# A change to a kernel

A Trainium2 kernel in raw Bass. Each change is traced through the code before it is run; then its result is given, and at the end why.

## The inputs

From the reference program:

~~~python
kernel_name = 'mk_flamingo_gated_d1_seqx_r8_c1d5ba'
~~~

The reference program's inputs, by name, type and shape:

~~~text
x: float32 [16, 128, 128]
ctx_768: float32 [16, 77, 96]
g_xattn: float32 [1]
g_ffn: float32 [1]
L0_xattn_Wq: float32 [128, 128]
L0_xattn_bq: float32 [128]
L0_xattn_Wkv: float32 [256, 96]
L0_xattn_bkv: float32 [256]
L0_xattn_Wo: float32 [128, 128]
L0_xattn_bo: float32 [128]
L0_ffn_Wg: float32 [4, 128, 4]
L0_ffn_bg: float32 [4, 4]
L0_ffn_W1: float32 [4, 128, 512]
L0_ffn_b1: float32 [4, 512]
L0_ffn_W2: float32 [4, 512, 128]
L0_ffn_b2: float32 [4, 128]
~~~

## The kernel

This version passes the check below. Parts that the changes do not touch are left out, as marked.

~~~python
from contextlib import ExitStack
import concourse.bass as bass
from concourse import mybir
P = 128
F32 = mybir.dt.float32
F32R = mybir.dt.float32r
BF16 = mybir.dt.bfloat16
ALU = mybir.AluOpType
ACT = mybir.ActivationFunctionType
AX = mybir.AxisListType
EPS = 1e-5
def flamingo_gated_block(
    nc: bass.Bass,
    x: bass.AP,
    ctx_in: bass.AP,
    g_xattn: bass.AP,
    g_ffn: bass.AP,
    WqT: bass.AP,
    WkvT: bass.AP,
    WoT: bass.AP,
    columns_in: bass.AP,
    bo: bass.AP,
# ... lines 23 to 27 left out
):
    L, B, D = x.shape
    C, _, M = ctx_in.shape
    ROUNDS, _, E = Wg.shape
    F = W1.shape[2]
    H = 16
    DH = D // H
    SCALE = float(DH) ** -0.5
    HQ = 32 // DH
    NQ = P // 32
    N = B * L
    CH = 512
    NC = N // CH
    TC = CH // P
    NF = F // P
    STEPS = ROUNDS * NC
    HM = HQ * M
    ROUTES = [(i,) for i in range(NC)] + [(i, i + 1) for i in range(NC, STEPS, 2)]
    TP = 2 * TC
    UNITS = STEPS * E
    GATE_OPS = 11
    WIDE_OPS = 10
    assert L == P and D == P and H == HQ * NQ and N % CH == 0 and F == NF * P and B % TC == 0 and NC == 4
    assert M <= P and C <= P and TC * M <= CH and F == CH and NF == 4 and STEPS == B
    KC = 3
    NZ = 2
    PAIRS = NQ // NZ
    HP = NZ * HM
    BLOCKS = -(-HP // P)
# ... lines 57 to 69 left out
    with ExitStack() as stack:
        def sb(name, shape, dt=F32):
            return stack.enter_context(nc.sbuf_tensor(name, shape, dt))
        def sem(name):
            return stack.enter_context(nc.semaphore(name))
        ps = stack.enter_context(nc.psum_tensor("ps", [P, 8, CH], F32))
# ... lines 76 to 79 left out
        before = sb("before", [P, E, E])
        after = sb("after", [P, E, E])
# ... lines 82 to 84 left out
        NCOL = E * NF + E + 3
# ... lines 86 to 122 left out
        x_hi = sb("x_hi", [P, NC, CH], F32R)
        lga = sb("lga", [P, TP, E])
        lg = sb("lg", [P, TP, E])
        beat_ge = sb("beat_ge", [P, TP, E, E])
        beat_gt = sb("beat_gt", [P, TP, E, E])
# ... lines 128 to 137 left out
        def early(name, shape, dt=F32):
            return attention.enter_context(nc.sbuf_tensor(name, shape, dt))
# ... lines 140 to 154 left out
        cw_d = nc.dram_tensor("cw_rows", (2, TP * E, P), F32).ap()
# ... lines 156 to 166 left out
        moe_ld = sem("moe_ld")
        router_ld = sem("router_ld")
        out_st = sem("out_st")
        c_zero = sem("c_zero")
# ... lines 171 to 174 left out
        order_step = sem("order_step")
        order_ready = sem("order_ready")
        headmask_ready = sem("headmask_ready")
        tg_ready = sem("tg_ready")
# ... lines 179 to 212 left out
        x_split = sem("x_split")
        logits_done = sem("logits_done")
        gate_step = sem("gate_step")
        th_done = sem("th_done")
        wgt_done = sem("wgt_done")
        cw_ready = sem("cw_ready")
        cwT_done = sem("cwT_done")
        cwT_moved = sem("cwT_moved")
        cw_st = sem("cw_st")
        cwb_ld = [sem(f"cwb_ld{c}") for c in range(NC)]
        w1_done = sem("w1_done")
        gelu_done = sem("gelu_done")
        hi_done = sem("hi_done")
        lo_done = sem("lo_done")
        y_done = sem("y_done")
        y_read = sem("y_read")
        added = sem("added")
        fin_mm = sem("fin_mm")
        fin_done = sem("fin_done")
        SC = 0
        TB = 4
        YB = 4
        FIN = (6, 7, 6, 7)
        def acc(b):
            return ps[:, 6 + b % 2, :]
        jobs = {}
        last_on = {}
        read_no = {}
        reads_of = {"act": 0, "dve": 0}
        def job(key, reader, bank):
            jobs[key] = (len(jobs), reader, bank, last_on.get(bank))
            last_on[bank] = key
        def reads(key, reader):
            reads_of[reader] += 1
            read_no[key] = reads_of[reader]
        job(("K", 0), "act", 3)
        job(("XN", "a"), "act", 4)
        job(("Q", "a"), "act", 5)
        job(("V", 0), "act", 7)
        job(("XN", "b"), "act", 4)
        job(("Q", "b"), "act", 5)
        job(("XN", "c"), "act", 4)
        job(("K", 1), "dve", 6)
        job(("V", 1), "act", 7)
        job(("Q", "c"), "act", 5)
        job("BO", "dve", 6)
        last_early = dict(last_on)
        XT_AT = (10, 13)
        LG_AT = (13, 15)
        CWT0_AT = 15
        GATE0_SLOT = 15
        ROUTER0_SLOT = 14
        WEIGHTS0_SLOT = 15
        ROUTER1_SLOT = 15
        K_AT = {8: 3}
        V_AT = {10: 3}
        XN_AT = {2: 1, 5: 2, 8: 3}
        Q_AT = {2: 1, 5: 2, 9: 3}
        BUSY = set(XN_AT) | set(Q_AT) | set(XT_AT) | set(LG_AT)
        W_LAG = 0
        GROUPS = (0, 4, 8, 10)
        WD_AT = (1, 1)
        turn = [0]
        def next_job(key, reader):
            job(key, reader, TB + turn[0] % 2)
            turn[0] += 1
        for b in range(B):
            c, r = b // TC + 1, b % TC
            next_job(("PT", b, 2), "act")
            next_job(("PT", b, 1), "act")
            if b in XN_AT:
                next_job(("XN", XN_AT[b]), "act")
            if b in XT_AT:
                next_job(("XT", XT_AT.index(b)), "act")
            if b in LG_AT:
                next_job(("LG", LG_AT.index(b)), "router")
            next_job(("PT", b, 0), "act")
            if b in Q_AT:
                next_job(("Q", Q_AT[b]), "act")
            if b in K_AT:
                next_job(("K", K_AT[b]), "act")
            if b in V_AT:
                next_job(("V", V_AT[b]), "act")
            if b == CWT0_AT:
                next_job(("CWT", 0), "cwT")
            if b == 0:
                job(("V", 2), "dve", 7)
                job(("K", 2), "dve", 6)
                last_early.update({6: ("K", 2), 7: ("V", 2)})
        next_job(("CWT", 1), "cwT")
        next_job(("XT", 2), "act")
        reads(("K", 0), "act")
        reads(("XN", "a"), "act")
        reads(("Q", "a"), "act")
        reads(("XN", "b"), "act")
        reads(("V", 0), "act")
        reads(("Q", "b"), "act")
        reads(("XN", "c"), "act")
# ... lines 311 to 331 left out
        def moved(eng, key):
            reader, n = jobs[key][1], read_no.get(key)
            if reader == "act":
                eng.wait_ge(job_act, n)
            elif reader == "dve":
                eng.wait_ge(job_dve, n)
            elif reader == "router":
                eng.wait_ge(gate_step, GATE_OPS * key[1] + 2)
            else:
                eng.wait_ge(cwT_moved, key[1] + 1)
        def written(eng, key):
            eng.wait_ge(job_mm, jobs[key][0] + 1)
        def bank(key):
            return ps[:, jobs[key][2], :]
        def probs_read(b):
            return max(jobs[("PT", b, g)][0] for g in range(3)) + 1
        LN = [(0, "a"), (0, "b"), (0, "c"), (0, 1), (0, 2), (0, 3), (1, 0), (1, 1), (1, 2), (1, 3)]
        def batches(part):
            if part == "a":
                return range(0, 1)
            if part == "b":
                return range(1, 2)
            if part == "c":
                return range(2, TC)
            return range(TC * part, TC * (part + 1))
        def part_of(b):
            return "a" if b == 0 else "b" if b == 1 else "c" if b < TC else b // TC
        def measured(norm, part):
            return sum(len(batches(p)) for _, p in LN[:LN.index((norm, part)) + 1])
        def columns(part):
            at = batches(part)[0] % TC
            return slice(at * L, (at + len(batches(part))) * L)
        POOL_LN = {0: (0, 1), 4: (0, 2), 6: (0, 3), 10: (1, 0), 11: (1, 1), 15: (1, 2)}
        NORMALISE = {1: 1}
        NORMALISE_P = {4: 2, 7: 3}
        MOMENTS = {3: (0, 2), 5: (0, 3), 8: (1, 0), 10: (1, 1), 15: (1, 2)}
        SPLIT_X = {10: 0, 13: 1}
        def chunks(q):
            return len(ROUTES[q])
        def LG(q):
            return bank(("LG", q))[:, 0:TC * 2 * E]
        def gate_ops(q):
            return GATE_OPS * min(q, 2) + WIDE_OPS * max(0, q - 2)
        def CWT(q):
            return (bank(("CWT", q)) if q < 2 else ps[:, 7, :])[0:chunks(q) * TC * E, 0:P]
        SP_PIECES = 6
        WP = E * F // 8
        W_AT = (5, 6, 7, 8, 9, 10, 12, 13)
        WIDE_AT = {1: 2, 5: 3}
        LOGITS_AT = {2: 2, 6: 3}
        ROUTER_AT = {2: 2, 6: 3}
        GATE_AT = {2: 2, 6: 3}
        WEIGHTS_AT = {3: 2, 7: 3}
        CWT_AT = {5: 2, 8: 3}
        MOVE_AT = {5: 2, 8: 3}
# ... lines 387 to 397 left out
        def _(sp):
# ... lines 399 to 413 left out
            sp.dma_start(bg_row[:, :], bg.rearrange("r e -> (r e)").unsqueeze(0)
                          .to_broadcast([P, ROUNDS * E])).then_inc(router_ld, 16)
            sp.dma_start(wg_in[:, :, :], Wg.rearrange("r h e -> h r e")).then_inc(router_ld, 16)
            def place_v(c):
                moved(sp, ("V", c))
                if c == 0:
                    sp.wait_ge(fill_done, 1)
                if c == 1:
                    sp.wait_ge(refill_done, 1)
                if c >= 2:
                    sp.wait_ge(pv_done, TC * (c - 1))
                for z, j, k, row, row_end, m, m_end in pieces[0:SP_PIECES] if c == 0 else pieces:
                    sp.dma_start(v_st[row:row_end, c % 2, k, z, DH * j:DH * (j + 1), :],
                                 v_sb[m:m_end, c, z, DH * j:DH * (j + 1), :]).then_inc(v_ld[c], 16)
# ... lines 428 to 463 left out
        def _(pool):
# ... lines 465 to 478 left out
            def row_heads_from():
                nc.gpsimd.memset(row_head[:, :, :, :, :], 1.0).then_inc(row_step, 1)
                pool.wait_ge(row_step, 1)
                for z in range(NZ):
                    nc.gpsimd.affine_select(out=row_head[:, z, :, :, :], in_=row_head[:, z, :, :, :],
                                            compare_op=ALU.is_ge, fill=0.0, base=(2 * P - HM) * z,
                                            pattern=[[P, KC], [-M, HQ], [0, DH]],
                                            channel_multiplier=1).then_inc(row_step, 1)
            def row_heads_to():
                pool.wait_ge(row_step, 1 + NZ)
                for z in range(NZ):
                    nc.gpsimd.affine_select(out=row_head[:, z, :, :, :], in_=row_head[:, z, :, :, :],
                                            compare_op=ALU.is_ge, fill=0.0, base=M - 1 - (2 * P - HM) * z,
                                            pattern=[[-P, KC], [M, HQ], [0, DH]],
                                            channel_multiplier=-1).then_inc(row_ready, 1)
            def expert_order():
                nc.gpsimd.memset(wg_w[:, :, :], 0.0).then_inc(zero_done, 1)
                nc.gpsimd.memset(before[:, :, :], 1.0).then_inc(order_step, 1)
                nc.gpsimd.memset(after[:, :, :], 1.0).then_inc(order_step, 1)
                pool.wait_ge(order_step, 2)
                nc.gpsimd.affine_select(out=before[:, :, :], in_=before[:, :, :], compare_op=ALU.is_ge, fill=0.0,
                                        base=-1, pattern=[[1, E], [-1, E]], channel_multiplier=0).then_inc(order_ready, 1)
                nc.gpsimd.affine_select(out=after[:, :, :], in_=after[:, :, :], compare_op=ALU.is_ge, fill=0.0,
                                        base=-1, pattern=[[-1, E], [1, E]], channel_multiplier=0).then_inc(order_ready, 1)
            def rstd_of(norm, c):
                n, tt = LN.index((norm, c)) + 1, slice(batches(c)[0], batches(c)[-1] + 1)
                pool.wait_ge(mv_ready, measured(norm, c))
                nc.gpsimd.tensor_scalar(veps[:, tt], mv[:, tt, 1], EPS, None, ALU.add).then_inc(veps_ready, 1)
                pool.wait_ge(veps_ready, n)
                nc.gpsimd.tensor_tensor(rstd[:, tt], veps[:, tt], minus_half[:, tt], ALU.pow).then_inc(rstd_ready, 1)
            def normalise(c):
                pool.wait_ge(rstd_ready, LN.index((1, c)) + 1)
                written(pool, ("XN", "c" if c == 0 else c))
                for b in range(TC * c, TC * (c + 1)):
                    nc.gpsimd.tensor_scalar(xn[:, b, :], x_sb[:, b, :], mv[:, b, 0:1], rstd[:, b:b + 1],
                                            ALU.subtract, ALU.mult).then_inc(x1n_ready, 1)
            headm = head_mask[:, :].unsqueeze(2).to_broadcast([P, HQ, M])
            def normalise_x(c):
                pool.wait_ge(rstd_ready, LN.index((0, c)) + 1)
                pool.wait_ge(xn_ready, TC * c)
                for b in batches(c):
                    nc.gpsimd.tensor_scalar(xn[:, b, :], x_sb[:, b, :], mv[:, b, 0:1], rstd[:, b:b + 1],
                                            ALU.subtract, ALU.mult).then_inc(xn_ready, 1)
            def stage_k(b):
                s, at = b % 2, slice(b * M, b * M + M)
                moved(pool, ("K", b // TC))
                if b == 1:
                    pool.wait_ge(k_stage, 1)
                if b >= 2:
                    pool.wait_ge(scores_done, b - 1)
                nc.gpsimd.tensor_tensor(k_st[:, s, :].rearrange("p (h m) -> p h m", m=M),
                                        kT[:, at].unsqueeze(1).to_broadcast([P, HQ, M]), headm,
                                        ALU.mult).then_inc(k_stage, 1)
            def add_bias(c):
                if c == 0:
                    moved(pool, "BO")
                pool.wait_ge(xn_ready, TC * (c + 1))
                nc.gpsimd.tensor_tensor(x_sb[:, TC * c:TC * (c + 1), :], x_sb[:, TC * c:TC * (c + 1), :],
                                        bo_row[:, :].unsqueeze(1).to_broadcast([P, TC, D]), ALU.add).then_inc(xadd_done, 1)
            def split_w(p):
                s = slice(p * WP, (p + 1) * WP)
                if p == 0:
                    pool.wait_ge(w_hi, 32)
                    pool.wait_ge(moe_ld, 16 * 2)
                nc.gpsimd.tensor_tensor(w1_lo[:, s], w1_in[:, s], w1_hi[:, s].bitcast(F32),
                                        ALU.subtract).then_inc(w_split, 1)
                nc.gpsimd.tensor_tensor(w2_lo[:, s], w2_in[:, s], w2_hi[:, s].bitcast(F32),
                                        ALU.subtract).then_inc(w_split, 1)
# ... lines 547 to 591 left out
        def _(act):
# ... lines 593 to 598 left out
            def move_v(c):
                written(act, ("V", c))
                nc.scalar.activation(v_sb[:, c, :, :, :],
                                     bank(("V", c))[0:M, :].rearrange("m (b z w) -> m z w b", z=NZ, w=HQ * DH),
                                     ACT.Copy).then_inc(job_act, 1)
            def move_k(c):
                written(act, ("K", c))
                if c == 0:
                    act.wait_ge(cols_ld, 16)
                nc.scalar.activation(kT[:, TC * M * c:TC * M * (c + 1)], bank(("K", c))[:, 0:TC * M],
                                     ACT.Identity, bias=bk_c[:, 0:1]).then_inc(job_act, 1)
            def move_xn(c):
                g, at = batches(c)[0] // TC % 2, columns(c)
                written(act, ("XN", c))
                if c == 2:
                    written(act, ("Q", "c"))
                if c == 3:
                    written(act, ("Q", 1))
                nc.scalar.activation(xnT[:, g, at], bank(("XN", c))[:, at], ACT.Copy).then_inc(job_act, 1)
            def stage_q(c):
                g, at = batches(c)[0] // TC % 2, columns(c)
                written(act, ("Q", c))
                if c == 2 or c == 3:
                    act.wait_ge(scores_done, TC * (c - 1))
                nc.scalar.activation(q_st[:, g, at], bank(("Q", c))[:, at], ACT.Identity,
                                     bias=bq_s[:, 0:1], scale=-SCALE).then_inc(job_act, 1)
            def subtract_most(b):
                if b >= 2:
                    act.wait_ge(job_mm, probs_read(b - 2))
                act.wait_ge(least_done[1], b + 1)
                for h in range(2 * HQ, H):
                    q, j = h // HQ, h % HQ
                    t = nc.scalar.activation(below[:, b % 2, h * M:(h + 1) * M], ps[:, SC + q, j * M:(j + 1) * M],
                                             ACT.Identity, scale=-1.0, bias=least[:, b % 2, h:h + 1])
                t.then_inc(below_done[1], 1)
            def exponentials(b, g):
                written(act, ("PT", b, g))
                if b >= 2:
                    act.wait_ge(pv_done, b - 1)
                lo, hi = GROUPS[g], GROUPS[g + 1]
                nc.scalar.activation(probT[:, b % 2, lo:hi, :],
                                     bank(("PT", b, g))[:, 0:(hi - lo) * L].rearrange("p (c l) -> p c l", l=L),
                                     ACT.Exp).then_inc(job_act, 1)
            def move_cur(c):
                if c < NC - 1:
                    written(act, ("XT", c))
                    nc.scalar.activation(cur[:, CH * c:CH * (c + 1)], bank(("XT", c)), ACT.Copy).then_inc(job_act, 1)
                else:
                    act.wait_ge(xt_done, 1)
                    nc.scalar.activation(cur[:, CH * c:CH * (c + 1)], ps[:, 7, :], ACT.Copy).then_inc(cur_ready, 1)
            def gate(q):
                act.wait_ge(gate_step, gate_ops(q + 1))
                n = chunks(q) * TC
                nc.scalar.activation(th[:, 0:n, :], half_d[:, 0:n, :], ACT.Tanh).then_inc(th_done, 1)
            def move_logits(q):
                act.wait_ge(lgw_done, q - 1)
                if q > 2:
                    act.wait_ge(logits_done, q - 2)
                n = chunks(q)
                nc.scalar.activation(lgs[:, 0:n, :], ps[:, 6, 0:n * P].rearrange("p (s l) -> p s l", s=n),
                                     ACT.Copy).then_inc(lgw_moved, 1)
            def move_cwT(q):
                n = chunks(q) * TC * E
                if q < 2:
                    written(act, ("CWT", q))
                else:
                    act.wait_ge(cwT_done, q - 1)
                if q >= 1:
                    act.wait_ge(cw_st, 16 * q)
                nc.scalar.activation(cwT[0:n, :], CWT(q), ACT.Copy).then_inc(cwT_moved, 1)
            act.wait_ge(cols_ld, 16)
            nc.scalar.activation(bq_s[:, :], cols[:, NCOL - 3:NCOL - 2], ACT.Copy, scale=-SCALE).then_inc(bq_ready, 1)
            act.wait_ge(c_ready, 1)
            nc.scalar.activation(bv_w[:, :], ident[:, :], ACT.Identity, scale=0.0, bias=bv_c[:, 0:1]).then_inc(bv_wide, 1)
            move_k(0)
            move_xn("a")
            act.wait_ge(bq_ready, 1)
            stage_q("a")
            move_xn("b")
            move_v(0)
            stage_q("b")
            move_xn("c")
            subtract_most(0)
            act.wait_ge(gates_ld, 32)
            nc.scalar.activation(tgates[:, :], gates[:, :], ACT.Tanh).then_inc(tg_ready, 1)
            stage_q("c")
            move_v(1)
            for b in range(B):
                c, r = b // TC + 1, b % TC
                exponentials(b, 2)
                if b == GATE0_SLOT:
                    gate(0)
                if b not in BUSY and b + 1 < B:
                    subtract_most(b + 1)
                exponentials(b, 1)
                if b in XT_AT:
                    move_cur(XT_AT.index(b))
                if b == CWT0_AT:
                    move_cwT(0)
                if b in XN_AT:
                    move_xn(XN_AT[b])
                if b in BUSY and b + 1 < B:
                    subtract_most(b + 1)
                if b in Q_AT:
                    stage_q(Q_AT[b])
                exponentials(b, 0)
                if b in V_AT:
                    move_v(V_AT[b])
                if b in K_AT:
                    move_k(K_AT[b])
            gate(1)
            def gelu(u, k):
                act.wait_ge(w1_done, NF * u + k + 1)
                if u >= 1:
                    act.wait_ge(lo_done, NF * (u - 1) + k + 1)
                e = u % E
                nc.scalar.activation(g_sb[:, k, :], ps[:, k, :], ACT.Gelu_apprx_tanh,
                                     bias=b1_c[:, e * NF + k:e * NF + k + 1]).then_inc(gelu_done, 1)
            def high(u, k):
                act.wait_ge(gelu_done, NF * u + k + 1)
                if u >= 2:
                    act.wait_ge(y_done, u - 1)
                nc.scalar.activation(h_hi[:, u % 2, k, :], g_sb[:, k, :], ACT.Copy).then_inc(hi_done, 1)
            def hidden(u):
                gelu(u, 0)
                gelu(u, 1)
                high(u, 0)
                gelu(u, 2)
                high(u, 1)
                gelu(u, 3)
                high(u, 2)
                high(u, 3)
            gelu(0, 0)
            gelu(0, 1)
            high(0, 0)
            gelu(0, 2)
            high(0, 1)
            gelu(0, 3)
            move_cwT(1)
            high(0, 2)
            high(0, 3)
            move_cur(2)
            for u in range(UNITS):
# ... lines 742 to 747 left out
                if u in GATE_AT:
                    gate(GATE_AT[u])
                if u in MOVE_AT:
                    move_cwT(MOVE_AT[u])
        @block.vector
        def _(dve):
            def moments(norm, c):
                if norm == 0:
                    dve.wait_ge(x_first if c == "a" else x_second if c == "b" else x_in[batches(c)[0] // TC], 16)
                else:
                    dve.wait_ge(x1_done, TC * (c + 1))
                for b in batches(c):
                    nc.vector.bn_stats(stats[:, b, :], x_sb[:, b, :]).then_inc(bn_step, 1)
                dve.wait_ge(bn_step, measured(norm, c))
                for b in batches(c):
                    nc.vector.bn_aggr(mv[:, b, :], stats[:, b, :]).then_inc(mv_ready, 1)
            def normalise(c):
                dve.wait_ge(rstd_ready, LN.index((0, c)) + 1)
                for b in batches(c):
                    nc.vector.tensor_scalar(xn[:, b, :], x_sb[:, b, :], mv[:, b, 0:1], rstd[:, b:b + 1],
                                            ALU.subtract, ALU.mult).then_inc(xn_ready, 1)
            def stage_k0():
                moved(dve, ("K", 0))
                dve.wait_ge(headmask_ready, 1)
                headm = head_mask[:, :].unsqueeze(2).to_broadcast([P, HQ, M])
                nc.vector.tensor_tensor(k_st[:, 0, :].rearrange("p (h m) -> p h m", m=M),
                                        kT[:, 0:M].unsqueeze(1).to_broadcast([P, HQ, M]), headm,
                                        ALU.mult).then_inc(k_stage, 1)
            def copy_k(c):
                written(dve, ("K", c))
                nc.vector.tensor_scalar(kT[:, TC * M * c:TC * M * (c + 1)], bank(("K", c))[:, 0:TC * M],
                                        bk_c[:, 0:1], None, ALU.add).then_inc(job_dve, 1)
            def copy_v(c):
                written(dve, ("V", c))
                nc.vector.tensor_copy(v_sb[:, c, :, :, :],
                                      bank(("V", c))[0:M, :].rearrange("m (b z w) -> m z w b", z=NZ, w=HQ * DH)).then_inc(job_dve, 1)
            def smallest(b, half):
                two = slice(2 * half, 2 * half + 2)
                scores = ps[:, SC + 2 * half:SC + 2 * half + 2, 0:HM].rearrange("p q (h m) -> p q h m", m=M)
                dve.wait_ge(scores_done, b + 1)
                if b >= 2 and half == 1:
                    dve.wait_ge(below_done[1], b - 1)
                nc.vector.tensor_reduce(least[:, b % 2, :].rearrange("p (q h) -> p q h", q=NQ)[:, two, :], scores, AX.X,
                                        ALU.min).then_inc(least_done[half], 1)
            def subtract(b):
                scores = ps[:, SC:SC + 2, 0:HM].rearrange("p q (h m) -> p q h m", m=M)
                dve.wait_ge(least_done[0], b + 1)
                if b >= 2:
                    dve.wait_ge(job_mm, probs_read(b - 2))
                nc.vector.tensor_tensor(below[:, b % 2, 0:2 * HM].rearrange("p (q h m) -> p q h m", q=2, m=M),
                                        least[:, b % 2, 0:2 * HQ].rearrange("p (q h) -> p q h", q=2).unsqueeze(3)
                                        .to_broadcast([P, 2, HQ, M]), scores, ALU.subtract).then_inc(below_done[0], 1)
            def normalise_o(b):
                dve.wait_ge(pv_done, b + 1)
                nc.vector.reciprocal(rT_sb[:, :], acc(b)[:, L:2 * L]).then_inc(rec_done, 1)
                dve.wait_ge(rec_done, b + 1)
                if b >= 2:
                    dve.wait_ge(wo_done, b - 1)
                nc.vector.tensor_tensor(oT_sb[:, b % 2, :], acc(b)[:, 0:L], rT_sb[:, :], ALU.mult).then_inc(oT_ready, 1)
            def add_residual(b):
                dve.wait_ge(wo_done, b + 1)
                dve.wait_ge(xadd_done, b // TC + 1)
                nc.vector.scalar_tensor_tensor(out=x1_sb[:, b, :], in0=acc(b)[:, 2 * L:2 * L + D],
                                               scalar=tgates[:, 0:1], in1=x_sb[:, b, :],
                                               op0=ALU.mult, op1=ALU.add).then_inc(x1_done, 1)
            def split_x(i):
                c = i % NC
                if i < NC - 1:
                    moved(dve, ("XT", c))
                elif i == NC - 1:
                    dve.wait_ge(cur_ready, 1)
                else:
                    dve.wait_ge(added, E * (i - NC) + E)
                    dve.wait_ge(w1_done, E * NF * (i - NC + 1))
                cc = cur[:, c * CH:(c + 1) * CH]
                nc.vector.tensor_copy(x_hi[:, c, :], cc).then_inc(x_hi_done, 1)
                dve.wait_ge(x_hi_done, i + 1)
                nc.vector.tensor_tensor(x_lo[:, c, :], cc, x_hi[:, c, :].bitcast(F32),
                                        ALU.subtract).then_inc(x_split, 1)
            def low(u, k):
                dve.wait_ge(hi_done, NF * u + k + 1)
                if u >= 2:
                    dve.wait_ge(y_done, u - 1)
                nc.vector.tensor_tensor(h_lo[:, u % 2, k, :], g_sb[:, k, :],
                                        h_hi[:, u % 2, k, :].bitcast(F32), ALU.subtract).then_inc(lo_done, 1)
            def share(u):
                e, i = u % E, u // E
                dve.wait_ge(y_done, u + 1)
                dve.wait_ge(cwb_ld[i % NC], 16 * (i // NC + 1))
                if u >= 2:
                    dve.wait_ge(added, u - 1)
                nc.vector.scalar_tensor_tensor(out=contrib[:, u % 2, :], in0=ps[:, YB + u % 2, :],
                                               scalar=b2_c[:, e:e + 1], in1=cwb[i % NC][:, e, :],
                                               op0=ALU.add, op1=ALU.mult).then_inc(y_read, 1)
            def add_share(u):
                c = u // E % NC
                cc = cur[:, c * CH:(c + 1) * CH]
                dve.wait_ge(y_read, u + 1)
                if u >= 1:
                    dve.wait_ge(added, u)
                nc.vector.tensor_tensor(cc, cc, contrib[:, u % 2, :], ALU.add).then_inc(added, 1)
            def router(q):
                if q == 0:
                    dve.wait_ge(order_ready, 2)
                t = [gate_ops(q)]
                def step(ins):
                    t[0] = t[0] + 1
                    ins.then_inc(gate_step, 1)
                def settle():
                    dve.wait_ge(gate_step, t[0])
                r = ROUTES[q][0] // NC
                T = chunks(q) * TC
                ts = slice(0, T)
                bgr = bg_row[:, r * E:(r + 1) * E].unsqueeze(1).to_broadcast([P, T, E])
                if q < 2:
                    written(dve, ("LG", q))
                    dve.wait_ge(router_ld, 16 * 2)
                else:
                    dve.wait_ge(logits_done, q - 1)
                if q < 2:
                    lg_v = LG(q).rearrange("p (t n) -> p t n", t=T)
                    step(nc.vector.tensor_tensor(lga[:, ts, :], lg_v[:, :, 0:E], bgr, ALU.add))
                    settle()
                    step(nc.vector.tensor_tensor(lg[:, ts, :], lg_v[:, :, E:2 * E], lga[:, ts, :], ALU.add))
                else:
                    lg_v = ps[:, 6 if q < NC else 7, 0:T * 32].rearrange("p (t w) -> p t w", t=T)
                    step(nc.vector.tensor_tensor(lg[:, ts, :], lg_v[:, :, 0:E], bgr, ALU.add))
                settle()
                other = lg[:, ts, :].unsqueeze(2).to_broadcast([P, T, E, E])
                mine = lg[:, ts, :].unsqueeze(3).to_broadcast([P, T, E, E])
                step(nc.vector.tensor_tensor(beat_ge[:, ts, :, :], other, mine, ALU.is_ge))
                step(nc.vector.tensor_tensor(beat_gt[:, ts, :, :], other, mine, ALU.is_gt))
                settle()
                step(nc.vector.tensor_tensor(beat_ge[:, ts, :, :], beat_ge[:, ts, :, :],
                                             before[:, :, :].unsqueeze(1).to_broadcast([P, T, E, E]), ALU.mult))
                step(nc.vector.tensor_tensor(beat_gt[:, ts, :, :], beat_gt[:, ts, :, :],
                                             after[:, :, :].unsqueeze(1).to_broadcast([P, T, E, E]), ALU.mult))
                settle()
                step(nc.vector.tensor_tensor(beat_ge[:, ts, :, :], beat_ge[:, ts, :, :], beat_gt[:, ts, :, :], ALU.add))
                settle()
                step(nc.vector.tensor_reduce(rank[:, ts, :], beat_ge[:, ts, :, :], AX.X, ALU.add))
                settle()
                step(nc.vector.scalar_tensor_tensor(out=sel_lg[:, ts, :], in0=rank[:, ts, :], scalar=2.0,
                                                    in1=lg[:, ts, :], op0=ALU.is_lt, op1=ALU.mult))
                settle()
                step(nc.vector.tensor_reduce(sel_sum[:, ts], sel_lg[:, ts, :], AX.X, ALU.add))
                settle()
                step(nc.vector.scalar_tensor_tensor(out=half_d[:, ts, :],
                                                    in0=sel_sum[:, ts].unsqueeze(2).to_broadcast([P, T, E]),
                                                    scalar=-0.5, in1=lg[:, ts, :], op0=ALU.mult, op1=ALU.add))
            def of_chunk(q, tile, i):
                if q < NC:
                    return tile[:, 0:TC, :]
                return tile[:, :, :].rearrange("p (t n) e -> p n t e", n=2)[:, i]
            def weights(q):
                dve.wait_ge(th_done, q + 1)
                n = chunks(q) * TC
                nc.vector.tensor_scalar(wgt[:, 0:n, :], th[:, 0:n, :], 0.5, 0.5, ALU.mult,
                                        ALU.add).then_inc(wgt_done, 1)
                dve.wait_ge(wgt_done, q + 1)
                if 1 <= q < 3:
                    written(dve, ("CWT", q - 1))
                if q >= 3:
                    dve.wait_ge(cwT_done, q - 2)
                for i in range(chunks(q)):
                    t = nc.vector.scalar_tensor_tensor(
                        out=cw[:, i, :, :].rearrange("p e t -> p t e"), in0=of_chunk(q, rank, i), scalar=2.0,
                        in1=of_chunk(q, wgt, i), op0=ALU.is_lt, op1=ALU.mult)
                t.then_inc(cw_ready, 1)
            HALF = CH // 2
            HT = TC // 2
            def share_half(h):
                u, e, c = UNITS - 1, E - 1, NC - 1
                at = slice(h * HALF, (h + 1) * HALF)
                dve.wait_ge(y_done, u + 1 + h)
                dve.wait_ge(cwb_ld[c], 16 * ROUNDS)
                dve.wait_ge(added, u - 1)
                nc.vector.scalar_tensor_tensor(out=contrib[:, u % 2, at], in0=ps[:, YB + 1 - h, at],
                                               scalar=b2_c[:, e:e + 1], in1=cwb[c][:, e, at],
                                               op0=ALU.add, op1=ALU.mult).then_inc(y_read, 1)
            def add_half(h):
                u = UNITS - 1
                at = slice((NC - 1) * CH + h * HALF, (NC - 1) * CH + (h + 1) * HALF)
                dve.wait_ge(y_read, u + 1 + h)
                dve.wait_ge(added, u)
                nc.vector.tensor_tensor(cur[:, at], cur[:, at], contrib[:, u % 2, h * HALF:(h + 1) * HALF],
                                        ALU.add).then_inc(added, 1)
            def finish_half(h):
                at = slice(TC * (NC - 1) + HT * h, TC * (NC - 1) + HT * (h + 1))
                dve.wait_ge(fin_mm, NC + h)
                nc.vector.scalar_tensor_tensor(
                    out=out_sb[:, at, :], in0=ps[:, FIN[1 - h], 0:HALF].rearrange("p (b d) -> p b d", b=HT),
                    scalar=tgates[:, 1:2], in1=x1_sb[:, at, :], op0=ALU.mult, op1=ALU.add).then_inc(fin_done, 1)
            def finish(c):
                dve.wait_ge(fin_mm, c + 1)
                nc.vector.scalar_tensor_tensor(
                    out=out_sb[:, TC * c:TC * (c + 1), :], in0=ps[:, FIN[c], :].rearrange("p (b d) -> p b d", b=TC),
                    scalar=tgates[:, 1:2], in1=x1_sb[:, TC * c:TC * (c + 1), :],
                    op0=ALU.mult, op1=ALU.add).then_inc(fin_done, 1)
            nc.vector.memset(v_st[:, 0, :, :, :, :], 0.0).then_inc(fill_done, 1)
            dve.wait_ge(c_ready, 2)
            nc.vector.tensor_reduce(head_mask[:, :], head_at[:, :, :].rearrange("p q h -> p h q"), AX.X,
                                    ALU.add).then_inc(headmask_ready, 1)
            moments(0, "a")
            moments(0, "b")
            normalise("a")
            moments(0, "c")
            stage_k0()
            normalise("b")
            normalise("c")
            smallest(0, 1)
            smallest(0, 0)
            subtract(0)
            dve.wait_ge(cols_ld, 16)
            copy_k(1)
            moments(0, 1)
            for b in range(B):
                c, r = b // TC + 1, b % TC
                if b >= 2:
                    normalise_o(b - 2)
                if b + 1 < B:
                    smallest(b + 1, 1)
                if b >= 3:
                    add_residual(b - 3)
                if b + 1 < B:
                    smallest(b + 1, 0)
                if b + 1 < B:
                    subtract(b + 1)
                if b == WEIGHTS0_SLOT:
                    weights(0)
                if b in MOMENTS:
                    moments(*MOMENTS[b])
                if b in NORMALISE:
                    normalise(NORMALISE[b])
                if b == 0:
                    written(dve, "BO")
                    dve.wait_ge(bo_gated, 1)
                    nc.vector.scalar_tensor_tensor(out=bo_row[:, :], in0=bank("BO")[:, 0:D], scalar=tgates[:, 0:1],
                                                   in1=bo_in[:, :], op0=ALU.mult, op1=ALU.add).then_inc(job_dve, 1)
                    copy_v(2)
                    copy_k(2)
                if b in SPLIT_X:
                    split_x(SPLIT_X[b])
                if b == ROUTER0_SLOT:
                    router(0)
                if b == ROUTER1_SLOT:
                    router(1)
                if b == 2:
                    dve.wait_ge(router_ld, 16 * 2)
                    nc.vector.tensor_copy(wg_s[:, :, 0, :], wg_in[:, :, :]).then_inc(wg_split, 1)
                    dve.wait_ge(wg_split, 1)
                    nc.vector.tensor_tensor(wg_s[:, :, 1, :], wg_in[:, :, :], wg_s[:, :, 0, :].bitcast(F32),
                                            ALU.subtract).then_inc(wg_split, 1)
                    dve.wait_ge(zero_done, 1)
                    nc.vector.tensor_copy(wg_w[:, :, 0:E], wg_in[:, :, :]).then_inc(wg_split, 1)
            normalise_o(B - 2)
            add_residual(B - 3)
            weights(1)
            normalise_o(B - 1)
            low(0, 0)
            low(0, 1)
            split_x(NC - 2)
            low(0, 2)
            low(0, 3)
            add_residual(B - 2)
            for u in range(UNITS):
                i = u // E
                if u + 1 < UNITS:
                    low(u + 1, 0)
                if u >= 1:
                    add_share(u - 1)
                if u == 0:
                    add_residual(B - 1)
                    moments(1, NC - 1)
                if u + 1 < UNITS:
                    low(u + 1, 1)
                if u % E == 0 and E <= u < UNITS - (NC - 1) * E:
                    split_x(i - 1 + NC)
                if u + 1 < UNITS:
                    low(u + 1, 2)
                    low(u + 1, 3)
                if u == 3:
                    split_x(NC - 1)
                if u in ROUTER_AT:
                    router(ROUTER_AT[u])
                if u in WEIGHTS_AT:
                    weights(WEIGHTS_AT[u])
                if u + 1 < UNITS:
                    share(u)
                if u % E == 1 and i > STEPS - NC:
# ... lines 1038 to 1045 left out
        def _(pe):
            mm = nc.tensor.matmul
            tr = nc.tensor.transpose
            def claim(key):
                held = jobs[key][3]
                if held is not None:
                    moved(pe, held)
            def warm(out, n):
                for _ in range(n):
                    mm(out, ident[:, :], ident[:, :], start=True, stop=True)
            pe.wait_ge(c_ready, 1)
            def project_k(c):
                key = ("K", c)
                claim(key)
                pe.wait_ge(ctx_ld[c], 16)
                pe.wait_ge(wkv_ld, 16)
                mm(bank(key)[:, 0:TC * M].rearrange("p (b m) -> p b m", b=TC), wkv_t[:, 0, :],
                   ctxT[:, TC * c:TC * (c + 1), :], start=True, stop=True).then_inc(job_mm, 1)
            def transpose_xn(c):
                key = ("XN", c)
                claim(key)
                pe.wait_ge(xn_ready, batches(c)[-1] + 1)
                for b in batches(c):
                    m = tr(bank(key)[:, b % TC * L:(b % TC + 1) * L], xn[:, b, :], ident[:, :])
                m.then_inc(job_mm, 1)
            def project_q(c):
                key = ("Q", c)
                claim(key)
                moved(pe, ("XN", c))
                g, at = batches(c)[0] // TC % 2, columns(c)
                pe.wait_ge(wq_ld, 16)
                mm(bank(key)[:, at], wq_t[:, :], xnT[:, g, at], start=True, stop=True).then_inc(job_mm, 1)
            def begin_v(c, some):
                key = ("V", c)
                claim(key)
                pe.wait_ge(ctx_ld[c], 16)
                pe.wait_ge(wkv_ld, 16)
                for t in some:
                    m = mm(bank(key)[0:M, t * D:(t + 1) * D], ctxT[:, TC * c + t, :], wkv_t[:, 1, :], start=True, stop=True)
                return m
            def project_v(c):
                begin_v(c, range(TC)).then_inc(job_mm, 1)
            def scores(b):
                c, at = b // TC, slice(b % TC * L, b % TC * L + L)
                moved(pe, ("Q", part_of(b)))
                pe.wait_ge(k_stage, b + 1)
                if b >= 1:
                    pe.wait_ge(below_done[0], b)
                    pe.wait_ge(below_done[1], b)
                for q in range(NQ):
                    rows = slice(32 * q, 32 * q + 32)
                    t = mm(ps[:, SC + q, 0:HM], q_st[rows, c % 2, at], k_st[rows, b % 2, :], start=True, stop=True)
                t.then_inc(scores_done, 1)
            def transpose_probs(b, g):
                key = ("PT", b, g)
                claim(key)
                if GROUPS[g] < BLOCKS:
                    pe.wait_ge(below_done[0], b + 1)
                if GROUPS[g + 1] > BLOCKS:
                    pe.wait_ge(below_done[1], b + 1)
                for k in range(GROUPS[g], GROUPS[g + 1]):
                    n, at = rows_of[k % BLOCKS], k // BLOCKS * HP + k % BLOCKS * P
                    o = (k - GROUPS[g]) * L
                    t = tr(bank(key)[0:n, o:o + L], below[:, b % 2, at:at + n], ident[:, :])
                t.then_inc(job_mm, 1)
            def weigh_values(b):
                c = b // TC
                pe.wait_ge(job_act, max(read_no[("PT", b, g)] for g in range(3)))
                if c == 0:
                    pe.wait_ge(v_ld[c], 16 * SP_PIECES)
                    pe.wait_ge(v_side, 16 * (len(pieces) - SP_PIECES))
                else:
                    pe.wait_ge(v_ld[c], 16 * len(pieces))
                if b == 0:
# ... lines 1120 to 1137 left out
            def project_o(b):
                pe.wait_ge(oT_ready, b + 1)
                mm(acc(b)[:, 2 * L:2 * L + D], oT_sb[:, b % 2, :], wo_t[:, :], start=True, stop=True).then_inc(wo_done, 1)
            def transpose_x(c):
                if c < NC - 1:
                    claim(("XT", c))
                    into = bank(("XT", c))
                else:
                    into = ps[:, 7, :]
                pe.wait_ge(x1n_ready, TC * (c + 1))
                for t in range(TC):
                    m = tr(into[:, t * L:(t + 1) * L], xn[:, TC * c + t, :], ident[:, :])
                m.then_inc(job_mm if c < NC - 1 else xt_done, 1)
            def logits(q):
                claim(("LG", q))
                pe.wait_ge(wg_split, 2)
                pe.wait_ge(x_split, ROUTES[q][-1] + 1)
                r = ROUTES[q][0] // NC
                wg = wg_s[:, r, :, :].rearrange("p s e -> p (s e)")
                for n, i in enumerate(ROUTES[q]):
                    c = i % NC
                    for t in range(TC):
                        o = LG(q)[:, (n * TC + t) * 2 * E:(n * TC + t + 1) * 2 * E]
                        at = slice(t * P, t * P + P)
                        mm(o, x_hi[:, c, at], wg, start=True, stop=False)
                        m = mm(o, x_lo[:, c, at], wg, start=False, stop=True)
                m.then_inc(job_mm, 1)
            def wide_logits(q):
                pe.wait_ge(wg_split, 3)
                wg = wg_w[:, ROUTES[q][0] // NC, :]
                if q < NC:
                    if q == 2:
                        pe.wait_ge(x1_done, B - 1)
                        moved(pe, ("XT", 2))
                    else:
                        pe.wait_ge(gate_step, gate_ops(q - 1) + 1)
                        pe.wait_ge(cur_ready, 1)
                    for t in range(TC):
                        m = mm(ps[32 * t:32 * t + 32, 6, 0:P], wg, cur[:, CH * q + P * t:CH * q + P * t + P],
                               start=True, stop=True)
                else:
                    pe.wait_ge(added, E * (ROUTES[q][-1] - NC) + E)
                    pe.wait_ge(gate_step, gate_ops(q - 1) + 1)
                    pe.wait_ge(cwT_moved, q)
                    for n, i in enumerate(ROUTES[q]):
                        tokens = cur[:, CH * (i % NC):CH * (i % NC) + CH].rearrange("p (s h l) -> p h s l", s=2, h=2)
                        for h in range(2):
                            at = 32 * (2 * h + n)
                            m = mm(ps[at:at + 32, 6, 0:2 * P].rearrange("p (s l) -> p s l", s=2), wg, tokens[:, h],
                                   start=True, stop=True)
                m.then_inc(lgw_done, 1)
            def transpose_logits(q):
                pe.wait_ge(lgw_moved, q - 1)
                for s in range(chunks(q)):
                    m = tr(ps[:, 6 if q < NC else 7, s * P:(s + 1) * P], lgs[:, s, :], ident[:, :])
                m.then_inc(logits_done, 1)
            def transpose_weights(q):
                n = chunks(q)
                if q < 2:
                    claim(("CWT", q))
                if q == 2:
                    pe.wait_ge(cur_ready, 1)
                pe.wait_ge(cw_ready, q + 1)
                if q >= 3:
                    pe.wait_ge(cwT_moved, q)
                tr(CWT(q), cw[:, 0:n, :, :].rearrange("p i e t -> p (i e t)"),
                   ident[:, :]).then_inc(job_mm if q < 2 else cwT_done, 1)
            def up(u):
                e, i = u % E, u // E
                c = i % NC
                pe.wait_ge(x_split, i + 1)
                for k in range(NF):
                    w = slice(e * F + k * P, e * F + (k + 1) * P)
                    if u >= 1:
                        pe.wait_ge(gelu_done, NF * (u - 1) + k + 1)
                    mm(ps[:, k, :], w1_hi[:, w], x_hi[:, c, :], start=True, stop=False)
                    mm(ps[:, k, :], w1_hi[:, w], x_lo[:, c, :], start=False, stop=False)
                    mm(ps[:, k, :], w1_lo[:, w], x_hi[:, c, :], start=False, stop=True).then_inc(w1_done, 1)
            def down(u):
                e = u % E
                if u >= 2:
                    pe.wait_ge(y_read, u - 1)
                yb = ps[:, YB + u % 2, :]
                for k in range(NF):
                    w = slice((e * NF + k) * D, (e * NF + k + 1) * D)
# ... lines 1223 to 1228 left out
            def down_half(h):
                u, e = UNITS - 1, E - 1
                at = slice(h * (CH // 2), (h + 1) * (CH // 2))
                pe.wait_ge(y_read, u - 1 + h)
                yb = ps[:, YB + 1 - h, at]
                for k in range(NF):
                    w = slice((e * NF + k) * D, (e * NF + k + 1) * D)
# ... lines 1236 to 1241 left out
            def transpose_cur_half(h):
                pe.wait_ge(added, UNITS + h)
                pe.wait_ge(fin_done, NC - 2 + h)
                for t in range(TC // 2):
                    b = TC * (NC - 1) + h * (TC // 2) + t
                    m = tr(ps[:, FIN[1 - h], t * P:(t + 1) * P], cur[:, b * P:(b + 1) * P], ident[:, :])
                m.then_inc(fin_mm, 1)
            def transpose_cur(c):
                pe.wait_ge(added, E * (STEPS - NC + c) + E)
                if c >= 2:
                    pe.wait_ge(fin_done, c - 1)
                for t in range(TC):
                    b = c * TC + t
                    m = tr(ps[:, FIN[c], t * P:(t + 1) * P], cur[:, b * P:(b + 1) * P], ident[:, :])
                m.then_inc(fin_mm, 1)
            warm(bank("BO")[:, 0:P], 7)
# ... lines 1258 to 1274 left out
            for b in range(B):
# ... lines 1276 to 1282 left out
                if b in XT_AT:
                    transpose_x(XT_AT.index(b))
                if b in LG_AT:
                    logits(LG_AT.index(b))
                if b >= 2:
                    project_o(b - 2)
# ... lines 1289 to 1335 left out
_INS = ["x", "ctx_768", "g_xattn", "g_ffn", "WqT", "WkvT", "WoT", "columns", "L0_xattn_bo", "L0_ffn_Wg", "L0_ffn_bg",
        "L0_ffn_W1", "L0_ffn_W2"]
def kernel(**inputs):
# ... lines 1339 to 1343 left out
    D = given["L0_xattn_Wq"].shape[1]
    H = 16
    C = given["ctx_768"].shape[2]
# ... lines 1347 to 1359 left out
    for name in _INS:
        a = _np.ascontiguousarray(laid[name])
        arrays[f"in_{name}_dram"] = a
        args.append(nc.dram_tensor(f"in_{name}_dram", a.shape, _mybir.dt.from_np(a.dtype), kind="ExternalInput").ap())
    args.append(nc.dram_tensor("out_0_dram", laid["x"].shape, _mybir.dt.float32, kind="ExternalOutput").ap())
    flamingo_gated_block(nc, *args)
    r = _run(nc, [arrays], core_ids=[0])
    return _np.ascontiguousarray(_np.asarray(r.results[0]["out_0_dram"]).transpose(1, 0, 2))
~~~

## The check

Each version is built for the chip and then run in the instruction-level simulator with its race detector on. The run must end, and the outputs must be finite and agree with the reference within bounds. A version can fail by a data race, a semaphore race, a deadlock, NaN or inf, wrong values, a read of memory that it has not written, or a refusal by the build. The simulator fills memory that was never written with NaN and refuses most reads of bytes that still belong to an earlier tile.

## Change 1, to the kernel above

~~~diff
--- before.py
+++ after.py
@@ -260,10 +260,7 @@
         XT_AT = (10, 13)
         LG_AT = (13, 15)
         CWT0_AT = 15
-        GATE0_SLOT = 15
-        ROUTER0_SLOT = 14
-        WEIGHTS0_SLOT = 15
-        ROUTER1_SLOT = 15
+        ROUTER_SLOT = 15
         K_AT = {8: 3}
         V_AT = {10: 3}
         XN_AT = {2: 1, 5: 2, 8: 3}
@@ -686,14 +683,13 @@
             for b in range(B):
                 c, r = b // TC + 1, b % TC
                 exponentials(b, 2)
-                if b == GATE0_SLOT:
-                    gate(0)
                 if b not in BUSY and b + 1 < B:
                     subtract_most(b + 1)
                 exponentials(b, 1)
                 if b in XT_AT:
                     move_cur(XT_AT.index(b))
                 if b == CWT0_AT:
+                    gate(0)
                     move_cwT(0)
                 if b in XN_AT:
                     move_xn(XN_AT[b])
@@ -973,10 +969,12 @@
                     smallest(b + 1, 0)
                 if b + 1 < B:
                     subtract(b + 1)
-                if b == WEIGHTS0_SLOT:
-                    weights(0)
+                if b == ROUTER_SLOT:
+                    router(0)
                 if b in MOMENTS:
                     moments(*MOMENTS[b])
+                if b == ROUTER_SLOT:
+                    weights(0)
                 if b in NORMALISE:
                     normalise(NORMALISE[b])
                 if b == 0:
@@ -988,9 +986,7 @@
                     copy_k(2)
                 if b in SPLIT_X:
                     split_x(SPLIT_X[b])
-                if b == ROUTER0_SLOT:
-                    router(0)
-                if b == ROUTER1_SLOT:
+                if b == ROUTER_SLOT:
                     router(1)
                 if b == 2:
                     dve.wait_ge(router_ld, 16 * 2)
~~~

### Trace

1. Hunks in the diff's order.
- Constants: `GATE0_SLOT`, `ROUTER0_SLOT = 14`, `WEIGHTS0_SLOT` and `ROUTER1_SLOT` become `ROUTER_SLOT = 15`.
- ACT loop: `gate(0)` moves from after `exponentials(15, 2)` to just before `move_cwT(0)`. It touches `half_d`, `th`, `gate_step`, `th_done`.
- DVE loop: `router(0)` goes from the end of trip 14 to trip 15, after `subtract`, and `weights(0)` goes after `moments(1, 2)`. They touch the LG 0 bank, `lg`, `rank`, `half_d`, `gate_step`, `wgt`, `cw`.
- DVE loop, end: the old router(0) block goes, and `router(1)` stays in trip 15.

2. Names. The printed uses of the four old constants are all replaced, and `ROUTER_SLOT` is defined before the block functions. No operand, shape or tile changes, so legality and space are unaffected.

3. ACT hunk. `gate(0)` waits `gate_step` >= gate_ops(1) = 11, which are router(0)'s eleven steps. Could the later place reorder `th`? `weights(0)` waits `th_done` >= 1, and `move_cwT(0)` waits for job ("CWT", 0), whose transpose waits `cw_ready` >= 1. That chain runs gate, weights, transpose, move, in the new ACT order too. `exponentials(15, 1)` in front of it needs `below` of batch 15, made in DVE trip 14. This hunk closes on its own.

4. DVE buffers in trip 15. Router(0) writes `half_d` and `rank`; gate(0) reads `half_d`; `weights(0)` waits `th_done` and reads `rank`; only then does router(1) overwrite them. Router(1) is later in DVE order than that `th_done` wait, so gate(0)'s read is finished. Is the `rank` read by weights(0) safe? `gate_step` >= 11 had to be met before `th_done`, so all of router(0)'s writes have landed. Router(1)'s rewrite of `rank` follows the weights read, on the same in-order engine, with several settled steps between.

5. PSUM side of router(0). Who waits for it to read the LG 0 bank? `moved` for a "router" key is `eng.wait_ge(gate_step, GATE_OPS * key[1] + 2)`, which for LG 0 is `gate_step` >= 2. Only `step` in router increments `gate_step`, and `gate_ops(0)` is 0, so it is 0 until router(0) starts.

6. Which job claims that bank next? In trip 13 of the job loop the order is PT(13,2), PT(13,1), XT 1, LG 0, PT(13,0); 13 is in none of `XN_AT`, `Q_AT`, `K_AT`, `V_AT`. Trip 14 begins with PT(14,2). Banks alternate by `TB + turn[0] % 2`, so with LG 0 at turn t, PT(13,0) takes t+1 and PT(14,2) takes t+2, the same bank. Hence `jobs[("PT", 14, 2)][3]` is ("LG", 0), and `transpose_probs(14, 2)` starts with `claim`, a PE wait for `gate_step` >= 2.

7. What must DVE pass before router(0) now? Trip 15 issues `normalise_o(13)`, which waits `pv_done` >= 14, then, as 15 >= 3, `add_residual(12)`, which waits `wo_done` >= 13. Only afterwards comes `router(0)`. `smallest` and `subtract` are skipped, since b + 1 = 16 is not below B.

8. Where is `wo_done` 13 made? `project_o(12)` is in PE trip 14 by `if b >= 2: project_o(b - 2)`, printed after the `XT_AT` and `LG_AT` lines. Could PE issue PT(14,2) after it? The lines holding the transposes are left out, but `job_mm` is one count: `written` waits for `jobs[key][0] + 1`, so PE issue order must be job order. In trip 13 PT(13,2) precedes XT 1, which precedes project_o(11). The same unrolled body puts PT(14,2) before project_o(12).

9. Cycle: PE stops at PT(14,2) for `gate_step` >= 2. DVE issues router(0) only after add_residual(12), which needs project_o(12), behind that PE wait. The Trainium skill states that VectorE's queue is strict FIFO, and that TensorE's matmuls start and complete in program order, so neither can jump ahead. In the old order router(0) sat in trip 14, whose add_residual(11) needed only project_o(11) of PE trip 13, so no such loop existed.

10. Remaining places. LG 1 at trip 15 claims PT(15,2)'s bank, read by ACT, and moments(1, 2) waits `x1_done` >= 12, met by add_residual(11). Neither matters once the engines have stopped.

11. Weighing: the buffer orders hold, and no race or wrong value is reached. The wait cycle between PE's claim of the LG 0 bank and DVE's trip 15 depends on no timing, so the forecast is that the run never ends: a deadlock.

Verdict before the run: it deadlocks (chance of passing: 3 in 100).

### Result

The version deadlocked.

~~~text
DeadlockException: Deadlock detected!
simulate(): machine quiescent with 8 timeline(s) still parked — deadlock:
  Core 0: DVE waits for PE, PE waits for DVE.
  Core 0: DVE is stuck at I-2677 (Reciprocal, kernel.py:798): pv_done (Sem156) is 13 and must be >= 14. PE I-5176 (Matmult, kernel.py:1131) would add 1, but comes 38 instructions after I-5132, where PE is stuck; 2 more instructions would add to it.
  Core 0: PE is stuck at I-5132 (EventSemaphore, just before kernel.py:1105): gate_step (Sem170) is 0 and must be >= 2. DVE I-2687 (TensorTensor, kernel.py:865) would add 1, but comes 6 instructions after I-2677, where DVE is stuck; 101 more instructions would add to it.
  Core 0: PL is stuck at I-373 (TensorScalarPtr, kernel.py:503): mv_ready (Sem137) is 24 and must be >= 28. DVE I-2712 (BNStatsAggregate, kernel.py:759) would add 1, but comes 21 instructions after I-2677, where DVE is stuck; 7 more instructions would add to it.
  Core 0: SP is stuck at I-121 (DMACopy, kernel.py:438): cwT_moved (Sem175) is 0 and must be >= 1. ACT I-745 (Activation, kernel.py:665) would add 1, but comes 20 instructions after I-718, where ACT is stuck; 9 more instructions would add to it.
  Core 0: ACT is stuck at I-718 (EventSemaphore, just before kernel.py:636): job_mm (Sem145) is 66 and must be >= 67. PE I-5134 (Matmult, kernel.py:1105) would add 1, but comes 2 instructions after I-5132, where PE is stuck; 9 more instructions would add to it.
~~~

## Trying a fix

Step 9's cycle, stopping at step 7's earlier wait: DVE's `Reciprocal` in `normalise_o(13)` has `pv_done` 13 of 14; PE's claim has `gate_step` 0 of 2. Router(0) must precede that wait; the top of trip 15 keeps `ROUTER_SLOT` single.

~~~diff
--- before.py
+++ after.py
@@ -960,4 +960,6 @@
             for b in range(B):
                 c, r = b // TC + 1, b % TC
+                if b == ROUTER_SLOT:
+                    router(0)
                 if b >= 2:
                     normalise_o(b - 2)
@@ -970,6 +972,4 @@
                 if b + 1 < B:
                     subtract(b + 1)
-                if b == ROUTER_SLOT:
-                    router(0)
                 if b in MOMENTS:
                     moments(*MOMENTS[b])
~~~

The top of trip 15 directly follows trip 14's DVE work, so router(0) is issued exactly where the passing kernel issued it, and PE's claim opens. The remaining risk is the later gate(0): weights(0) now also needs PT(15,1). That transpose precedes LG 1 and CWT 0 in job order and needs nothing from weights(0) or router(1), so no new cycle appears. Counts and buffers stay unchanged. Left-out PE lines leave a little doubt. Chance of passing: 94 in 100.

The patched version passed the check.

The run confirms that the wait cycle is gone and that the later `gate(0)` and `weights(0)` are harmless in the simulator; the patched version was not run on a chip.

It cures the fault with no added order. It gives up `router(0)`'s move behind `add_residual(12)`: its DVE place is the passing kernel's.

"Router(0) must precede that wait" is too strong: PE's claim needs its first two steps, as `gate_step` >= 2.

## Why change 1 failed

The deciding rule lies in the code's own waits: the two steps of `router(0)` that read the LG 0 bank have to be issued before any DVE wait whose producer PE issues behind its claim of that bank. The Trainium skill adds that VectorE's queue is strict FIFO.

Before the change `router(0)` stood in trip 14, behind `normalise_o(12)`, whose wait is met without that claim.

A chip would hang likewise (not run), since these are real semaphore waits.

The trace in hindsight. Steps 5 to 7 decided it, and step 9 is right that PE's claim and DVE's trip 15 wait for each other, though DVE stops one call earlier than step 9 has it, at the `normalise_o(13)` that step 7 did name.

Step 3 is false in "needs `below` of batch 15, made in DVE trip 14": DVE makes only heads below 2*HQ; the rest come from `subtract_most(15)` on ACT, in its trip 14.

Step 9 is false in "needed only project_o(11)": `add_residual(11)` also waits `xadd_done` >= 3.

Step 8 inferred the unseen PE order from `job_mm`. The failing run shows PT(14,2) as PE's next job, with `job_mm` at 66 of 67, and the producer of `pv_done` 14 behind it. It does not show where `project_o(12)` stands, and the cycle through `normalise_o(13)` does not need that.

To carry over. When a block that frees a bank or buffer moves later in an in-order engine's program, find the next job that claims it and check whether the waits now ahead of the block need work queued behind that claim.
